# A change to a kernel

A Trainium2 kernel in raw Bass. Each change is traced through the code before it is run; then its result is given, and at the end why.

## The inputs

The reference program's inputs, by name, type and shape:

~~~text
L0_attn_x: float32 [8, 512, 128]
L0_attn_Wq: float32 [128, 1024]
L0_attn_bq: float32 [1024]
L0_attn_Wk: float32 [128, 64]
L0_attn_bk: float32 [64]
L0_attn_Wv: float32 [128, 64]
L0_attn_bv: float32 [64]
L0_attn_Wo: float32 [1024, 128]
L0_attn_bo: float32 [128]
L0_ffn_gate_w: float32 [128, 8]
L0_ffn_gate_b: float32 [8]
L0_ffn_w1: float32 [8, 128, 128]
L0_ffn_b1: float32 [8, 128]
L0_ffn_w2: float32 [8, 128, 128]
L0_ffn_b2: float32 [8, 128]
L0_ffn_w3: float32 [8, 128, 128]
L0_ffn_b3: float32 [8, 128]
~~~

## The kernel

This version passes the check below. Parts that the changes do not touch are left out, as marked.

~~~python
from contextlib import ExitStack
import concourse.bass as bass
from concourse import mybir
F32 = mybir.dt.float32
F32R = mybir.dt.float32r
ALU = mybir.AluOpType
ACT = mybir.ActivationFunctionType
AX = mybir.AxisListType
P = 128
EPS = 1e-5
def wait(engine, semaphore, value):
    if isinstance(value, int) and value <= 0:
        return
    engine.wait_ge(semaphore, value)
def at(start, count=1):
    return slice(start, start + count) if isinstance(start, int) else bass.ds(start, count)
def macaron_kernel(nc, x, Wq, bq, Wk, bk, Wv, bv, Wo, bo, gate_w, gate_b, w1, b1, w2, b2, w3, b3, out):
    B, S, D = x.shape
    E = gate_w.shape[1]
    DK = Wk.shape[1]
    H = Wq.shape[1] // DK
    TPB = S // P
    NT = B * TPB
    NCH = H * DK // P
    SLOT = 32
    GROUPS = B // TPB
    QUADS = H // TPB
    HPQ = H // QUADS
    STEPS = HPQ * TPB
    SCALE = float(DK) ** -0.5
    assert D == P and E == 8 and DK == 64 and TPB == 4 and HPQ == 4
    with ExitStack() as ctx:
        def sb(name, shape, dt=F32):
            return ctx.enter_context(nc.sbuf_tensor(name, shape, dt))
        def bank(name):
            return ctx.enter_context(nc.psum_tensor(name, [P, 512], F32))
        def sem(name):
            return ctx.enter_context(nc.semaphore(name))
# ... lines 39 to 73 left out
        VB = t2[:, 1, :].rearrange("p (j d) -> p j d", j=TPB)
# ... lines 75 to 80 left out
        wd = nc.dram_tensor("wd", [E, B, TPB, P], F32, kind="Internal").ap()
# ... lines 82 to 84 left out
        def small(k):
            return wb1[:, 5 + k // 2, 256 * (k % 2):256 * (k % 2 + 1)].rearrange("p (t e) -> p t e", e=E)
        pt, ta, tb, oh1, oh2, wtok = (small(k) for k in range(6))
        brow = wb1[0:ROWS, 4, 0:P]
        QA = sb("QA", [P, QUADS, HPQ, S], F32R)
        QB = sb("QB", [P, QUADS, HPQ, S], F32R)
        XA = sb("XA", [P, 2, S], F32R)
        KA = sb("KA", [P, S], F32R)
        KB = sb("KB", [P, S], F32R)
# ... lines 94 to 100 left out
        rzd = nc.dram_tensor("rzd", [2, 2, 2, S], F32, kind="Internal").ap()
        OT = sb("OT_xnT", [P, NCH, S])
        PT = picksT[:, :, :, :].rearrange("p u b t -> p (u b t)").rearrange("p (n s) -> p n s", s=S)
        PD = 4
# ... lines 105 to 111 left out
        OZ = wb1
        xh = QB[:, 0:2, :, :].rearrange("p u h s -> p (u h) s")
        xl = QB[:, 2:4, :, :].rearrange("p u h s -> p (u h) s")
        def xnT(f, b):
            return PT[:, b % PD, :] if f else OT[:, b, :]
# ... lines 117 to 141 left out
        def ffn_sems(f):
            names = ("xn_done", "xn_transposed", "xnT_ready", "logits_done", "gate_chain", "logits_biased",
                     "gate_exp", "probs_ready", "probs_transposed", "picked", "picks_transposed", "indT_ready",
                     "wT_ready", "wsum_done", "wd_written", "wb_loaded", "l1_done", "l2_done", "l3_done",
                     "relu1_done", "relu2_done", "l3_bank_free", "h1_high", "h1_ready", "h2_high", "h2_ready",
                     "x_low", "VB_zeroed", "v_chain", "v_ready", "v_transposed",
                     "VB_ready", "update_done", "x_updated")
            return {n: sem(f"f{f}_{n}") for n in names}
        F = [ffn_sems(0), ffn_sems(1)]
# ... lines 151 to 154 left out
        s_khi = sem("k_high")
        s_ksw, s_vhi, s_vsw = sem("keys_switched"), sem("values_high"), sem("values_switched")
        s_qhi = sem("q_high")
        s_qdup = sem("q_high_copied")
        s_s, s_max = sem("scores_for_max"), sem("max_done")
# ... lines 160 to 172 left out
        def x0_use(b, idx):
            return X0_START + X0_PER_B * b + idx
        def x1_use(b, idx):
            return X1_PER_B * b + idx
        def x0_of_q(b, i, ch):
            if i >= 2:
                return x0_use(b, 2 * (i - 2) + ch)
            if isinstance(b, int) and b == 0:
                return 1 + 3 * i + ch
            return x0_use(b - 1, 6 + 2 * i + ch)
        def x0_bank(use):
            if isinstance(use, int) and use < X0_START:
                return (X0, X1, psP[0], psO[1], psP[1], psO[0])[use]
            return X0
        def x0_of_k(b):
            return 0 if isinstance(b, int) and b == 0 else x0_use(b - 1, 4)
        def x0_of_v(b):
            return 3 if isinstance(b, int) and b == 0 else x0_use(b - 1, 5)
        def x1_of_xt(b):
            return 0 if isinstance(b, int) and b == 0 else x1_use(b - 1, 3)
        def x1_of_mt(b, i):
            first, last = (isinstance(b, int) and b == e for e in (0, B - 1))
            if i == 0:
                return 1 if first else x1_use(b - 1, 6)
            return x1_use(b, {1: 2 if first else 0, 2: 3 if last else 4, 3: 4 if last else 5}[i])
        def x1_of_op(b):
            return x1_use(b, 5) if isinstance(b, int) and b == B - 1 else x1_use(b + 1, 1)
        def x1_of_yt(b):
            return x1_use(b, 6) if isinstance(b, int) and b == B - 1 else x1_use(b + 1, 2)
        X1_ALL = X1_PER_B * B
        LAG = 3
        def side_steps(i, n, has_prev, has_next):
            todo = []
            if i or has_prev:
                if n == 6:
                    todo.append(("reciprocals", None))
            if i < 2 or has_next:
                qb, qi = (0, i + 2) if i < 2 else (1, i - 2)
                for ch, steps in ((0, (3, 4, 5, 6, 7)), (1, (7, 8, 9, 10, 15) if i == 1 else (8, 9, 10, 11, 15))):
                    if n == steps[0]:
                        todo.append(("q", (qb, qi, ch)))
                    if n == steps[1]:
                        todo.append(("q_high", (qb, qi, ch)))
                    if n in steps[2:4]:
                        todo.append(("q_low", (qb, qi, ch, steps.index(n) - 2)))
                    if n == steps[4]:
                        todo.append(("q_copy", (qb, qi, ch)))
            if i == 1 and has_next:
                todo += {7: [("x_normal", None)], 9: [("x_turn", None)], 10: [("x_turned", None)], 11: [("x_low", None)],
                         12: [("k", None)], 13: [("k_high", None)], 14: [("k_low", None)]}.get(n, [])
            if i == 2 and has_next:
                todo += {0: [("v", None)], 1: [("v_bias", None)]}.get(n, [])
            if i < QUADS - 1 or has_next:
                for k in range(STEPS):
                    if k * 13 // STEPS == n:
                        todo.append(("max", k))
                if n == 13:
                    todo.append(("max_row", None))
            if (i or has_prev) and n in (13, 14):
                todo.append(("scale", n - 13))
            if has_prev and i == 1:
                todo += {0: [("out", 0)], 1: [("out", 1)], 2: [("out", 2)], 3: [("out", 3)],
                         4: [("y_bias", None)], 6: [("y_back", None)], 7: [("add_y", None)]}.get(n, [])
            return todo
        def before(b, i, n, steps):
            if n >= steps:
                return b, i, n - steps
            return (b, i - 1, n - steps + STEPS) if i else (b - 1, QUADS - 1, n - steps + STEPS)
# ... lines 241 to 256 left out
        PARTS = [slice(0, NT // 2), slice(NT // 2, NT), slice(0, TPB), slice(TPB, NT), slice(0, NT - TPB), slice(NT - TPB, NT)]
        def bodies(engine, body):
            body(0, False, True)
            with engine.Fori(1, B - 1) as b:
                body(b, True, True)
            body(B - 1, True, False)
        @block.sync
        def _(sp):
            def load_x(b):
                sp.dma_start(xs[:, TPB * b:TPB * (b + 1), :], x[b].rearrange("(j p) d -> p j d", p=P)).then_inc(s_x[b], 16)
# ... lines 267 to 306 left out
            def place_max_row(b, i):
                wait(sp, s_x1d, x1_of_mt(b, i) + 1)
                sp.dma_start(QB[DK:DK + 1, i, :, :].rearrange("o h (j s) -> o (h j) s", j=TPB).bitcast(F32), mT.bitcast(F32)).then_inc(s_mrow, 16)
# ... lines 310 to 323 left out
            def attention():
                sp.wait_ge(s_wl, 4)
                sp.dma_start(wos[:, :, :], Wo.rearrange("(c p) n -> p c n", p=P)).then_inc(s_wo, 16)
                place_max_row(0, 0)
                def body(b, has_prev, has_next):
                    for i in range(QUADS):
                        if i:
                            send_sums(b, i - 1)
                        elif has_prev:
                            send_sums(b - 1, QUADS - 1)
                        if i + 1 < QUADS:
                            place_max_row(b, i + 1)
                        elif has_next:
                            place_max_row(b + 1, 0)
                bodies(sp, body)
# ... lines 339 to 347 left out
        def _(pool):
# ... lines 349 to 352 left out
            def q_copy(b, i, ch):
                wait(pool, s_qhi, 2 * (QUADS * b + i) + ch + 1)
                q = QA[0:DK, i, 2 * ch:2 * ch + 2, :].bitcast(F32)
                one = ones[0:DK, 0:1].unsqueeze(2).to_broadcast([DK, 2, S])
                pool.tensor_tensor(QB[0:DK, i, 2 * ch:2 * ch + 2, :], q, one, ALU.mult).then_inc(s_qdup, 1)
            def exp_low(b, i, n):
                N = STEPS * (QUADS * b + i) + n
                pool.wait_ge(s_exp, N + 1)
                pool.tensor_tensor(Pl[:, n % PD, :], PT[:, n % PD, :], Ph[:, n % PD, :].bitcast(F32), ALU.subtract
                                   ).then_inc(s_lop, 1)
            def xa_low(b):
                wait(pool, s_x1d, x1_of_xt(b) + 1)
                pool.tensor_tensor(XA[:, 1, :], xaT, XA[:, 0, :].bitcast(F32), ALU.subtract).then_inc(s_xal, 1)
            def weight_low(k):
                if k == 3:
                    pool.wait_ge(s_wh, 1)
                else:
                    pool.wait_ge(s_whd, k + 1)
                hi, lo = (wqhi[:, :], wqlo[:, :]) if k == 3 else (
                    t[:, k, :, :].rearrange("p e o -> p (e o)") for t in (whi, wlo))
                pool.tensor_tensor(lo, wraw[k], hi.bitcast(F32), ALU.subtract).then_inc(s_wl, 1)
            def gate(f):
                s = F[f]
                for stage, arg in gate_steps(f):
                    if stage == "turn":
                        if f == 1 and arg == B - 1:
                            pool.wait_ge(s_sc, QUADS * B)
                            pads()
                        pool.wait_ge(s["xnT_ready"], arg + 1)
                        pool.tensor_tensor(xl[:, arg, :], xnT(f, arg), xh[:, arg, :].bitcast(F32), ALU.subtract
                                           ).then_inc(s["x_low"], 1)
                    elif stage == "weights":
                        weight_low(arg)
            def pads():
                pool.memset(indp[:, :, :], 0.0)
                pool.memset(wp, 0.0).then_inc(s_pads, 1)
            def experts(f):
                s = F[f]
                def split2(e, m):
                    pool.wait_ge(s["h2_high"], m + 1)
                    pool.tensor_tensor(h2l[:, e % 2, :], t2[:, e % 2, :], h2h[:, e % 2, :].bitcast(F32), ALU.subtract
                                       ).then_inc(s["h2_ready"], 1)
                def body(b):
                    for e in range(E):
                        split2(e, E * b + e)
                with pool.Fori(0, B) as b:
                    body(b)
                pool.wait_ge(s["h2_ready"], B * E)
                pool.memset(VB, 0.0).then_inc(s["VB_zeroed"], 1)
            def add_update(b):
                pool.wait_ge(s_uc, b)
                xb = xs[:, TPB * b:TPB * (b + 1), :].rearrange("p j d -> p (j d)")
                pool.tensor_tensor(xb, xb, wb1[:, b - 1, :], ALU.add).then_inc(s_u, 1)
            def attention():
                for b in range(1, TPB - 1):
                    add_update(b)
                xa_low(0)
                for b in range(TPB - 1, B):
                    add_update(b)
                for i in range(2):
                    for ch in range(2):
                        q_copy(0, i, ch)
                def body(b, has_prev, has_next):
                    for i in range(QUADS):
                        for n in range(STEPS):
                            if n % TPB != TPB - 1:
                                exp_low(b, i, n)
                            for stage, arg in side_steps(i, n, has_prev, has_next):
                                if stage == "q_copy":
                                    q_copy(b + arg[0], *arg[1:])
                                elif stage == "x_low":
                                    xa_low(b + 1)
                bodies(pool, body)
            pool.wait_ge(s_bt, 1)
            pads()
            gate(0)
            experts(0)
            weight_low(3)
            attention()
            gate(1)
            experts(1)
        @block.tensor
        def _(pe):
            pe.wait_ge(s_id, 1)
            pe.wait_ge(s_rows, 16 * 7)
            pe.transpose(psP[0][:, 0:ROWS], brow[:, :], ident[0:ROWS, 0:ROWS]).then_inc(s_bt, 1)
            def product(out, layer, e, high, low):
                pe.matmul(out, whi[:, layer, e, :], high, start=True, stop=False)
                pe.matmul(out, whi[:, layer, e, :], low, start=False, stop=False)
                return pe.matmul(out, wlo[:, layer, e, :], high, start=False, stop=True)
            def layer1(s, e, m, b):
                wait(pe, s["relu1_done"], m - 1)
                product(psS[e % 2][:, :], 0, e, xh[:, at(b), :].rearrange("p o s -> p (o s)"),
                        xl[:, at(b), :].rearrange("p o s -> p (o s)")).then_inc(s["l1_done"], 1)
            def layer2(s, e, m):
                pe.wait_ge(s["h1_ready"], m + 1)
                wait(pe, s["relu2_done"], m - 1)
                product(psP[e % 2][:, :], 1, e, h1h[:, e % 2, :], h1l[:, e % 2, :]).then_inc(s["l2_done"], 1)
            def layer3(s, e, m):
                pe.wait_ge(s["h2_ready"], m + 1)
                pe.wait_ge(s["l3_bank_free"], m + 1)
                product(psO[e % 2][:, :], 2, e, h2h[:, e % 2, :], h2l[:, e % 2, :]).then_inc(s["l3_done"], 1)
            def gate(f):
                s = F[f]
                def turn_x(b):
                    pe.wait_ge(s["xn_done"], TPB * (b + 1))
                    wait(pe, s["xnT_ready"], b - 1)
                    for j in range(TPB):
                        mm = pe.transpose(psS[b % 2][:, P * j:P * (j + 1)], xn[:, b % 2, j, :], ident[:, :])
                    mm.then_inc(s["xn_transposed"], 1)
                def logits(b):
                    if f == 0 and b == 0:
                        pe.wait_ge(s_gb, 16 * (1 + TPB))
                    pe.wait_ge(s["xnT_ready"], b + 1)
                    q = b % TPB
                    pe.matmul(psO[b // TPB][SLOT * q:SLOT * (q + 1), :], gws[:, :], xnT(f, b), start=True, stop=True
                              ).then_inc(s["logits_done"], 1)
                pending = None
                for stage, arg in gate_steps(f):
                    if stage == "turn":
                        if f == 1 and arg == 0:
                            pe.wait_ge(s_oz, H * B)
                        turn_x(arg)
                        if pending is not None:
                            logits(pending)
                        pending = arg
                    elif pending is not None and stage in ("bias", "weights", "stats", "reciprocals"):
                        logits(pending)
                        pending = None
                    if stage == "probs":
                        pe.wait_ge(s["probs_ready"], arg + 1)
                        if f == 1 and arg == 1:
                            pe.wait_ge(s_x1d, X1_ALL)
                        for j in range(TPB):
                            mm = pe.transpose(psX[arg][:, P * j:P * (j + 1)], prs[:, arg, P * j:P * (j + 1)], ident[:, :])
                        mm.then_inc(s["probs_transposed"], 1)
                    elif stage == "picks":
                        pe.wait_ge(s["picked"], arg + 1)
                        if arg == 1:
                            pe.wait_ge(s["relu2_done"], 2)
                        elif f == 0:
                            pe.wait_ge(s_bc, 1)
                        for src, bank in ((indp, psX[arg]), (wp, psP[arg])):
                            for q in range(TPB):
                                b = TPB * arg + q
                                mm = pe.transpose(bank[:, P * q:P * (q + 1)],
                                                  src[:, TPB * b:TPB * (b + 1), :].rearrange("p t e -> p (t e)"), ident[:, :])
                            mm.then_inc(s["picks_transposed"], 1)
                    elif stage == "layer1":
                        if arg == 0:
                            pe.wait_ge(s["x_low"], 1)
                            if f == 0:
                                pe.wait_ge(s_wl, 1)
                        if arg < 2:
                            pe.wait_ge(s["xnT_ready"], B - 1 + arg)
                        layer1(s, arg, arg, 0)
                    elif stage == "layer2":
                        if f == 0:
                            pe.wait_ge(s_wl, 2)
                        if arg == 0:
                            pe.wait_ge(s["wT_ready"], 1)
                        layer2(s, arg, arg)
                    elif stage == "end_weigh":
                        for n in range(STEPS - LAG, STEPS):
                            weigh(B - 1, QUADS - 1, n)
                    elif stage == "out":
                        for k in arg:
                            out_proj(B - 1, k)
                    elif stage == "y_back":
                        y_back(B - 1)
                pe.wait_ge(s["indT_ready"], 1)
                pe.matmul(psX[0][:, 0:NT * E], ones[:, :], wtok[:, :, :].rearrange("p t e -> p (t e)"), start=True, stop=True
                          ).then_inc(s["picks_transposed"], 1)
            def experts(f):
                s = F[f]
                if f == 0:
                    pe.wait_ge(s_wl, 3)
                pe.wait_ge(s["x_low"], B)
                pe.wait_ge(s["wT_ready"], GROUPS)
                def body(b, has_next):
                    for e in range(E):
                        m = E * b + e
                        if e + 4 < E or has_next:
                            layer1(s, (e + 4) % E, m + 4, b if e + 4 < E else b + 1)
                        if e + 2 < E or has_next:
                            layer2(s, (e + 2) % E, m + 2)
                        layer3(s, e, m)
                body(0, True)
                with pe.Fori(1, B - 1) as b:
                    body(b, True)
                body(B - 1, False)
            def update(f):
                s = F[f]
                pe.wait_ge(s["v_ready"], 1)
                pe.wait_ge(s["wsum_done"], 1)
                pe.transpose(psX[0][:, 0:P], vrep[:, :, :].rearrange("p j e -> p (j e)"), ident[:, :]).then_inc(s["v_transposed"], 1)
                pe.wait_ge(s["VB_ready"], 1)
                for b in range(B - 3 if f == 0 else B):
                    apply_update(f, b)
            def apply_update(f, b):
                s = F[f]
                bank = update_banks[b % len(update_banks)]
                if f == 0 and b >= len(update_banks):
                    pe.wait_ge(s["x_updated"], 1)
                    wait(pe, s_uc, b - len(update_banks))
                elif f == 1:
                    wait(pe, s["x_updated"], b + 1 - len(update_banks))
                pe.matmul(bank[:, :], indT[:, b, :], VB.rearrange("p j d -> p (j d)"), start=True, stop=True
                          ).then_inc(s["update_done"], 1)
            def x_turn(b):
                pe.wait_ge(s_axn, b + 1)
                wait(pe, s_x1d, x1_of_xt(b))
                for j in range(TPB):
                    mm = pe.transpose(X1[:, P * j:P * (j + 1)], xn[:, 0, j, :], ident[:, :])
                mm.then_inc(s_x1f, 1)
            def k_proj(b):
                wait(pe, s_x1d, x1_of_xt(b) + 1)
                wait(pe, s_x0d, x0_of_k(b))
                pe.matmul(X0[:, :], wks[:, :], xaT, start=True, stop=True).then_inc(s_x0f, 1)
            def v_proj(b):
                bank = x0_bank(x0_of_v(b))
                if bank is X0:
                    wait(pe, s_x0d, x0_of_v(b))
                for j in range(TPB):
                    mm = pe.matmul(bank[:, DK * j:DK * (j + 1)], xaT[:, P * j:P * (j + 1)], wvs[:, :], start=True, stop=True)
                mm.then_inc(s_x0f, 1)
            def q_proj(b, i, ch):
                c = 2 * i + ch
                bank = x0_bank(x0_of_q(b, i, ch))
                if bank is X0:
                    wait(pe, s_x0d, x0_of_q(b, i, ch))
                if ch == 0:
                    pe.wait_ge(s_xal, b + 1)
                cols = slice(P * c, P * (c + 1))
                pe.matmul(bank[:, :], wqhi[:, cols], XA[:, 0, :], start=True, stop=False)
                pe.matmul(bank[:, :], wqhi[:, cols], XA[:, 1, :], start=False, stop=False)
                pe.matmul(bank[:, :], wqlo[:, cols], XA[:, 0, :], start=False, stop=True).then_inc(s_x0f, 1)
            def scores_for_max(b, i, k):
                g = QUADS * b + i
                if k in (0, STEPS // 2):
                    wait(pe, s_x0d, x0_of_q(b, i, 2 * k // STEPS) + 1)
                if k == 0:
                    if i == 0:
                        pe.wait_ge(s_khi, b + 1)
                wait(pe, s_max, STEPS * g + k - 1)
                h, j = k // TPB, k % TPB
                pe.matmul(psS[k % 2][:, :], QA[:, i, h, P * j:P * (j + 1)], (KAn if i == 0 else KA)[:, :], start=True, stop=True
                          ).then_inc(s_s, 1)
            def turn_max(b, i):
                pe.wait_ge(s_max, STEPS * (QUADS * b + i + 1))
                wait(pe, s_x1d, x1_of_mt(b, i))
                pe.transpose(X1[0:STEPS, 0:P], mx[:, i % 2, :], ident[:, :]).then_inc(s_x1f, 1)
            def scores(b, i, n):
                g = QUADS * b + i
                N = STEPS * g + n
                h, t = n // TPB, n % TPB
                if n == 0:
                    pe.wait_ge(s_mrow, 16 * (g + 1))
                    pe.wait_ge(s_qdup, 2 * (g + 1))
                    if i == 0:
                        pe.wait_ge(s_ksw, b + 1)
                wait(pe, s_exp, N - 1)
                ps = psP[n % 2][:, :]
                pe.matmul(ps, KA[:, P * t:P * (t + 1)], QA[:, i, h, :], start=True, stop=False)
                pe.matmul(ps, KB[:, P * t:P * (t + 1)], QB[:, i, h, :], start=False, stop=True).then_inc(s_st, 1)
            def weigh(b, i, n):
                N = STEPS * (QUADS * b + i) + n
                h, t = n // TPB, n % TPB
                if t == 0:
                    wait(pe, s_oz, HPQ * (QUADS * b + i) + h - 1)
                if n == 0 and i == 0:
                    pe.wait_ge(s_vsw, b + 1)
                    if isinstance(b, int) and b == 0:
                        pe.wait_ge(s_x0d, X0_START)
                if t == TPB - 1:
                    wait(pe, s_lod, HPQ * (QUADS * b + i) + h + 1)
                else:
                    wait(pe, s_lop, (TPB - 1) * (HPQ * (QUADS * b + i) + h) + t + 1)
                vh, vl = (v[:, t, h % 2:h % 2 + 2, :].rearrange("p u d -> p (u d)") for v in (Vh, Vl))
                ps = psO[h % 2][:, :]
                pe.matmul(ps, vh, Ph[:, n % PD, :], start=(t == 0), stop=False)
                pe.matmul(ps, vl, Ph[:, n % PD, :], start=False, stop=False)
                pe.matmul(ps, vh, Pl[:, n % PD, :], start=False, stop=(t == TPB - 1)).then_inc(s_pv, 1)
            def out_proj(b, k):
                if k == 0:
                    wait(pe, s_x1d, x1_of_op(b))
                    pe.wait_ge(s_wo, 16)
                pe.wait_ge(s_sc, QUADS * b + k + 1)
                for c in (2 * k, 2 * k + 1):
                    mm = pe.matmul(X1[:, :], wos[:, c, :], OT[:, c, :], start=(c == 0), stop=(c == NCH - 1))
                if c == NCH - 1:
                    mm.then_inc(s_x1f, 1)
            def y_back(b):
                wait(pe, s_x1d, x1_of_yt(b))
                for j in range(TPB):
                    mm = pe.transpose(X1[:, P * j:P * (j + 1)], yT[:, P * j:P * (j + 1)], ident[:, :])
                mm.then_inc(s_x1f, 1)
            def attention():
                pe.wait_ge(s_wa, 16 * 4)
                x_turn(0)
                apply_update(0, B - 3)
                apply_update(0, B - 2)
                k_proj(0)
                apply_update(0, B - 1)
                pe.wait_ge(s_wl, 4)
                q_proj(0, 0, 0)
                pe.wait_ge(s_uc, B - 1)
                q_proj(0, 0, 1)
                for k in range(STEPS):
                    scores_for_max(0, 0, k)
                    if k == 1:
                        q_proj(0, 1, 0)
                    elif k == 3:
                        v_proj(0)
                    elif k == 5:
                        q_proj(0, 1, 1)
                turn_max(0, 0)
                def body(b, has_prev, has_next):
                    for i in range(QUADS):
                        for n in range(STEPS):
                            late = before(b, i, n, LAG) if n >= LAG or i or has_prev else None
                            if late and n == 0:
                                weigh(*late)
                            scores(b, i, n)
                            if n and ("max_row", None) in side_steps(i, n - 1, has_prev, has_next):
                                turn_max(*((b, i + 1) if i + 1 < QUADS else (b + 1, 0)))
                            for stage, arg in side_steps(i, n, has_prev, has_next):
                                nb, ni = (b, i + 1) if i + 1 < QUADS else (b + 1, 0)
                                if stage == "out":
                                    out_proj(b - 1, arg)
                                elif stage == "y_back":
                                    y_back(b - 1)
                                elif stage == "q":
                                    q_proj(b + arg[0], arg[1], arg[2])
                                elif stage == "x_turn":
                                    x_turn(b + 1)
                                elif stage == "k":
                                    k_proj(b + 1)
                                elif stage == "v":
                                    v_proj(b + 1)
                                elif stage == "max":
                                    scores_for_max(nb, ni, arg)
                            if late and n:
                                weigh(*late)
                bodies(pe, body)
            gate(0)
            experts(0)
            update(0)
            attention()
            gate(1)
            experts(1)
            update(1)
        @block.scalar
        def _(act):
            def relu1(s, e, m):
                act.wait_ge(s["l1_done"], m + 1)
                wait(act, s["h1_ready"], m - 1)
                act.activation(t1[:, e % 2, :], psS[e % 2][:, :], ACT.Relu, bias=bcol[:, R_B1 + e:R_B1 + e + 1]
                               ).then_inc(s["relu1_done"], 1)
            def relu2(s, e, m):
                act.wait_ge(s["l2_done"], m + 1)
                wait(act, s["h2_ready"], m - 1)
                act.activation(t2[:, e % 2, :], psP[e % 2][:, :], ACT.Relu, bias=bcol[:, R_B2 + e:R_B2 + e + 1]
                               ).then_inc(s["relu2_done"], 1)
                wait(act, s["l3_done"], m - 1)
                act.wait_ge(s["relu2_done"], m + 1)
                act.copy(h2h[:, e % 2, :], t2[:, e % 2, :]).then_inc(s["h2_high"], 1)
            def wq_high():
                act.copy(wqhi[:, :], wraw[3]).then_inc(s_wh, 1)
            def root(k):
                act.wait_ge(s_var, k + 1)
                act.activation(std[:, PARTS[k]], var[:, PARTS[k]], ACT.Sqrt).then_inc(s_std, 1)
            def gate(f):
                s = F[f]
                for stage, arg in gate_steps(f):
                    if stage == "turn":
                        act.wait_ge(s["xn_transposed"], arg + 1)
                        if f == 1:
                            wait(act, s["x_low"], arg - PD + 1)
                            wait(act, s["logits_done"], arg - PD + 1)
                        act.copy(xh[:, arg, :], psS[arg % 2][:, :])
                        act.copy(xnT(f, arg), psS[arg % 2][:, :]).then_inc(s["xnT_ready"], 1)
                    elif stage == "picks":
                        if f == 0:
                            act.wait_ge(s_wl, 2)
                        else:
                            act.wait_ge(s["x_low"], B - 1 + arg)
                        act.wait_ge(s["picks_transposed"], 2 * arg + 2)
                        act.copy(wT[:, TPB * arg:TPB * (arg + 1), :].rearrange("p b t -> p (b t)"), psP[arg][:, :]
                                 ).then_inc(s["wT_ready"], 1)
                    elif stage == "layer1":
                        if arg == 0:
                            act.wait_ge(s["xn_transposed"], B)
                        relu1(s, arg, arg)
                    elif stage == "layer2":
                        if f == 0 and arg == 0:
                            act.wait_ge(s_wl, 3)
                        relu2(s, arg, arg)
                    elif stage == "root":
                        root(arg)
                        if f == 0 and arg == 0:
                            act.wait_ge(s_bt, 1)
                            act.copy(bcol[:, :], psP[0][:, 0:ROWS]).then_inc(s_bc, 1)
                    elif stage == "exp":
                        act.wait_ge(s["logits_biased"], arg + 1)
                        act.activation(prs[:, arg, :], lgs, ACT.Exp, bias=gst[:, arg, 0:1], accum_out=gst[:, arg, 1:2]
                                       ).then_inc(s["gate_exp"], 1)
                    elif stage == "end_head":
                        take_head(B - 1, QUADS - 1, HPQ - 1)
                    elif stage == "y_bias":
                        y_bias(B - 1)
            def experts(f):
                s = F[f]
                def body(b, has_next):
                    for e in range(E):
                        m = E * b + e
                        if e + 4 < E or has_next:
                            relu1(s, (e + 4) % E, m + 4)
                        if e + 2 < E or has_next:
                            relu2(s, (e + 2) % E, m + 2)
                body(0, True)
                with act.Fori(1, B - 1) as b:
                    body(b, True)
                body(B - 1, False)
            def x_turned(b):
                wait(act, s_x1f, x1_of_xt(b) + 1)
                if not (isinstance(b, int) and b == 0):
                    act.wait_ge(s_x0f, x0_of_q(b - 1, QUADS - 1, 1) + 1)
                act.copy(XA[:, 0, :], X1[:, :])
                act.copy(xaT, X1[:, :]).then_inc(s_x1d, 1)
            def k_high(b):
                wait(act, s_x0f, x0_of_k(b) + 1)
                wait(act, s_ksw, b)
                if not (isinstance(b, int) and b == 0):
                    act.wait_ge(s_s, STEPS * (QUADS * (b - 1) + 1))
                act.activation(KAn[:, :], X0[:, :], ACT.Identity, bias=bcol[:, R_BK:R_BK + 1]).then_inc(s_khi, 1)
            def q_high(b, i, ch):
                c = 2 * i + ch
                wait(act, s_x0f, x0_of_q(b, i, ch) + 1)
                wait(act, s_st, STEPS * (QUADS * b + i - QUADS + 1))
                bank = x0_bank(x0_of_q(b, i, ch))
                for r in range(2):
                    ins = act.activation(QA[0:DK, i, 2 * ch + r, :], bank[DK * r:DK * (r + 1), :], ACT.Identity,
                                         bias=bcol[DK * r:DK * (r + 1), R_BQ + c:R_BQ + c + 1])
                ins.then_inc(s_qhi, 1)
            def exponent(b, i, n):
                N = STEPS * (QUADS * b + i) + n
                act.wait_ge(s_st, N + 1)
                wait(act, s_pv, N - PD + 1)
                act.activation(PT[:, n % PD, :], psP[n % 2][:, :], ACT.Exp, scale=SCALE)
                act.activation(Ph[:, n % PD, :], psP[n % 2][:, :], ACT.Exp, scale=SCALE).then_inc(s_exp, 1)
            def take_head(b, i, h):
                act.wait_ge(s_pv, TPB * (H * b + HPQ * i + h + 1))
                wait(act, s_sc, QUADS * b + i - 1)
                act.copy(OZ[:, HPQ * (i % 2) + h, :], psO[h % 2][:, :]).then_inc(s_oz, 1)
            def y_bias(b):
                wait(act, s_x1f, x1_of_op(b) + 1)
                act.activation(yT, X1[:, :], ACT.Identity, bias=bcol[:, R_BO:R_BO + 1]).then_inc(s_x1d, 1)
            def copy_update(b):
                act.wait_ge(F[0]["update_done"], b + 1)
                act.copy(wb1[:, b - 1, :], update_banks[b % len(update_banks)][:, :]).then_inc(s_uc, 1)
            def attention():
                copy_update(1)
                root(2)
                for b in range(2, B - 3):
                    copy_update(b)
                x_turned(0)
                copy_update(B - 3)
                copy_update(B - 2)
                k_high(0)
                copy_update(B - 1)
                for i in range(2):
                    for ch in range(2):
                        q_high(0, i, ch)
                root(3)
                def body(b, has_prev, has_next):
                    for i in range(QUADS):
                        for n in range(STEPS):
                            exponent(b, i, n)
                            for stage, arg in side_steps(i, n, has_prev, has_next):
                                if stage == "q_high":
                                    q_high(b + arg[0], *arg[1:])
                                elif stage == "x_turned":
                                    x_turned(b + 1)
                                elif stage == "k_high":
                                    k_high(b + 1)
                                elif stage == "y_bias":
                                    y_bias(b - 1)
                            if n % TPB == LAG and (n > LAG or i or has_prev):
                                hb, hi, hn = before(b, i, n, LAG + 1)
                                take_head(hb, hi, hn // TPB)
                bodies(act, body)
            gate(0)
            experts(0)
            wq_high()
            attention()
            gate(1)
            experts(1)
        @block.vector
        def _(dve):
            for t in (gws, gbc, vrep):
                dve.memset(t[tuple(slice(None) for _ in t.shape)], 0.0)
            dve.memset(ones[:, :], 1.0)
            for e in range(E):
                dve.memset(prio[:, e:e + 1], float(E - e))
            dve.memset(lgs, 0.0)
            dve.memset(prs[0:1, 0, :], -1.0).then_inc(s_zero, 1)
            dve.wait_ge(s_zero, 1)
            dve.tensor_copy(Vh[:, :, 1, :], ones[:, 0:DK].unsqueeze(1).to_broadcast([P, TPB, DK]))
            dve.tensor_copy(Vl[:, :, 1, :], lgs[:, 0:DK].unsqueeze(1).to_broadcast([P, TPB, DK]))
            dve.tensor_copy(KB[DK:P, :], lgs[DK:P, :]).then_inc(s_zero, 1)
            dve.wait_ge(s_zero, 2)
            dve.tensor_copy(KB[DK:DK + 1, :], prs[0:1, 0, :]).then_inc(s_zero, 1)
            ln_count = [0]
            def ln_link(ins):
                ln_count[0] += 1
                ins.then_inc(s_ln, 1)
                dve.wait_ge(s_ln, ln_count[0])
            def tile_stats(b):
                for j in range(TPB):
                    ins = dve.bn_stats(stats[:, at(TPB * b + j), :].rearrange("p o k -> p (o k)"),
                                       xs[:, at(TPB * b + j), :].rearrange("p o d -> p (o d)"))
                return ins
            def moments(k):
                t = PARTS[k]
                ln_link(dve.tensor_tensor(mean[:, t], stats[:, t, 1], stats[:, t, 4], ALU.add))
                ln_link(dve.tensor_tensor(mdif[:, t], stats[:, t, 1], stats[:, t, 4], ALU.subtract))
                ln_link(dve.tensor_tensor(var[:, t], stats[:, t, 2], stats[:, t, 5], ALU.add))
                ln_link(dve.tensor_tensor(sq[:, t], mdif[:, t], mdif[:, t], ALU.mult))
                ln_link(dve.tensor_scalar(var[:, t], var[:, t], 1.0 / D, EPS, ALU.mult, ALU.add))
                ln_link(dve.tensor_scalar(mean[:, t], mean[:, t], 0.5, None, ALU.mult))
                dve.scalar_tensor_tensor(out=var[:, t], in0=sq[:, t], scalar=0.25, in1=var[:, t], op0=ALU.mult, op1=ALU.add
                                         ).then_inc(s_var, 1)
            def split1(s, e, m):
                dve.wait_ge(s["relu1_done"], m + 1)
                wait(dve, s["l2_done"], m - 1)
                dve.tensor_copy(h1h[:, e % 2, :], t1[:, e % 2, :]).then_inc(s["h1_high"], 1)
                dve.wait_ge(s["h1_high"], m + 1)
                dve.tensor_tensor(h1l[:, e % 2, :], t1[:, e % 2, :], h1h[:, e % 2, :].bitcast(F32), ALU.subtract
                                  ).then_inc(s["h1_ready"], 1)
            def invert(k):
                dve.wait_ge(s_std, k + 1)
                ln_link(dve.reciprocal(rstd[:, PARTS[k]], std[:, PARTS[k]]))
            def gate(f):
                s = F[f]
                count = [0]
                def link(ins):
                    count[0] += 1
                    ins.then_inc(s["gate_chain"], 1)
                    dve.wait_ge(s["gate_chain"], count[0])
                def normal(b):
                    wait(dve, s["xn_transposed"], b - 1)
                    for j in range(TPB):
                        t = TPB * b + j
                        dve.tensor_scalar(xn[:, b % 2, j, :], xs[:, t, :], mean[:, t:t + 1], rstd[:, t:t + 1],
                                          ALU.subtract, ALU.mult).then_inc(s["xn_done"], 1)
                def bias(g):
                    dve.wait_ge(s["logits_done"], TPB * (g + 1))
                    wait(dve, s["gate_exp"], g)
                    if f == 0 and g == 0:
                        dve.wait_ge(s_gb, 16 * (1 + TPB))
                    link(dve.tensor_scalar(lgs, psO[g][:, :], gbc[:, 0:1], None, ALU.add))
                    dve.tensor_reduce(gst[:, g, 0:1], lgs, AX.X, ALU.max, negate=True).then_inc(s["logits_biased"], 1)
                def probs(g):
                    dve.wait_ge(s["gate_exp"], g + 1)
                    link(dve.reciprocal(gst[:, g, 2:3], gst[:, g, 1:2]))
                    dve.tensor_scalar(prs[:, g, :], prs[:, g, :], gst[:, g, 2:3], None, ALU.mult).then_inc(s["probs_ready"], 1)
# ... lines 920 to 944 left out
                for stage, arg in gate_steps(f):
# ... lines 946 to 951 left out
                    elif stage == "moments":
                        if f == 0 or arg == 5:
                            ins.then_inc(s_stats, 1)
                            dve.wait_ge(s_stats, {0: 1, 1: 2, 5: 5}[arg])
# ... lines 956 to 992 left out
            def experts(f):
# ... lines 994 to 1000 left out
                def body(b, slot, last):
                    for e in range(E):
                        if e + 4 < E or not last:
                            split1(s, (e + 4) % E, E * b + e + 4)
                        if isinstance(b, int) and b == 0:
# ... lines 1006 to 1024 left out
                def link(ins):
                    count[0] += 1
                    ins.then_inc(s["v_chain"], 1)
                    dve.wait_ge(s["v_chain"], count[0])
# ... lines 1029 to 1044 left out
            def x_normal(b):
                wait(dve, s_x1f, 0 if isinstance(b, int) and b == 0 else x1_of_xt(b - 1) + 1)
                for j in range(TPB):
                    t = at(TPB * b + j)
                    ins = dve.tensor_scalar(xn[:, 0, j, :], xs[:, t, :].rearrange("p o d -> p (o d)"), mean[:, t], rstd[:, t],
                                            ALU.subtract, ALU.mult)
                ins.then_inc(s_axn, 1)
            def k_low(b):
                dve.wait_ge(s_khi, b + 1)
                dve.scalar_tensor_tensor(out=KBn, in0=X0[0:DK, :], scalar=bcol[0:DK, R_BK:R_BK + 1], in1=KAn[0:DK, :],
                                         op0=ALU.add, op1=ALU.subtract).then_inc(s_x0d, 1)
            def v_bias(b):
                wait(dve, s_x0f, x0_of_v(b) + 1)
                wait(dve, s_vsw, b)
                dve.tensor_tensor(Vn, x0_bank(x0_of_v(b))[:, 0:TPB * DK].rearrange("p (j d) -> p j d", j=TPB),
                                  bvb[:, :].unsqueeze(1).to_broadcast([P, TPB, DK]), ALU.add).then_inc(s_x0d, 1)
            def q_low(b, i, ch, r):
                c = 2 * i + ch
                wait(dve, s_qhi, 2 * (QUADS * b + i) + ch + 1)
                rows = slice(DK * r, DK * (r + 1))
                ins = dve.scalar_tensor_tensor(out=QA[DK:2 * DK, i, 2 * ch + r, :], in0=x0_bank(x0_of_q(b, i, ch))[rows, :],
                                               scalar=bcol[rows, R_BQ + c:R_BQ + c + 1], in1=QA[0:DK, i, 2 * ch + r, :],
                                               op0=ALU.add, op1=ALU.subtract)
                if r == 1:
                    ins.then_inc(s_x0d, 1)
            def row_max(b, i, k):
                dve.wait_ge(s_s, STEPS * (QUADS * b + i) + k + 1)
                dve.tensor_reduce(mx[:, i % 2, k:k + 1], psS[k % 2][:, :], AX.X, ALU.max).then_inc(s_max, 1)
            def max_turned(b, i):
                wait(dve, s_x1f, x1_of_mt(b, i) + 1)
                wait(dve, s_mrow, 16 * (QUADS * b + i))
                dve.tensor_copy(mT, X1[0:STEPS, 0:P]).then_inc(s_x1d, 1)
            def switch_keys(b):
                wait(dve, s_st, H * TPB * b)
                wait(dve, s_x0d, x0_of_k(b) + 1)
                dve.tensor_copy(KA[:, :], KAn[:, :])
                dve.tensor_copy(KB[0:DK, :], KBn).then_inc(s_ksw, 1)
            def switch_values(b):
                wait(dve, s_pv, H * TPB * b)
                wait(dve, s_x0d, x0_of_v(b) + 1)
                for u in (0, 2):
                    ins = dve.tensor_copy(Vh[:, :, u, :], Vn)
                ins.then_inc(s_vhi, 1)
                dve.wait_ge(s_vhi, b + 1)
                for u in (0, 2):
                    ins = dve.tensor_tensor(Vl[:, :, u, :], Vn, Vh[:, :, u, :].bitcast(F32), ALU.subtract)
                ins.then_inc(s_vsw, 1)
            def exp_low(b, i, n):
                g = QUADS * b + i
                dve.wait_ge(s_exp, STEPS * g + n + 1)
                dve.tensor_tensor(Pl[:, n % PD, :], PT[:, n % PD, :], Ph[:, n % PD, :].bitcast(F32), ALU.subtract
                                  ).then_inc(s_lod, 1)
            def reciprocals(b, i):
                g = QUADS * b + i
                wait(dve, s_zc, 16 * HPQ * (g + 1))
                wait(dve, s_rzd, 16 * g)
                dve.reciprocal(rc, zc).then_inc(s_rc, 1)
            def scale(b, i, par):
                g = QUADS * b + i
                slot = HPQ * (i % 2)
                if par == 0:
                    wait(dve, s_rzb, 32 * (g + 1))
                    if i == 0 and not (isinstance(b, int) and b == 0):
                        dve.wait_ge(s_x1f, x1_of_op(b - 1) + 1)
                rows = slice(DK * par, DK * (par + 1))
                ins = dve.tensor_tensor(OT[rows, 2 * i:2 * i + 2, :], OZ[rows, slot + par:slot + HPQ:2, :], rzb[rows, :, :],
                                        ALU.mult)
                if par == 1:
                    ins.then_inc(s_sc, 1)
            def add_y(b):
                wait(dve, s_x1f, x1_of_yt(b) + 1)
                xb = xs[:, at(TPB * b, TPB), :]
                dve.tensor_tensor(xb, xb, X1[:, :].rearrange("p (j d) -> p j d", j=TPB), ALU.add).then_inc(s_x1d, 1)
            def attention():
# ... lines 1119 to 1124 left out
                def updated_stats(b):
                    dve.wait_ge(s_u, b)
                    return tile_stats(b)
# ... lines 1128 to 1155 left out
                switch_values(0)
                def body(b, has_prev, has_next):
                    for i in range(QUADS):
                        for n in range(STEPS):
                            if n % TPB == 0 and (n or i or has_prev):
                                exp_low(*before(b, i, n, 1))
                            if i == 0 and n == LAG and has_prev:
                                switch_values(b)
                            for stage, arg in side_steps(i, n, has_prev, has_next):
                                nb, ni = (b, i + 1) if i + 1 < QUADS else (b + 1, 0)
                                pb, pi = (b, i - 1) if i else (b - 1, QUADS - 1)
# ... lines 1167 to 1182 left out
                                elif stage == "max_row":
                                    max_turned(nb, ni)
                                    if i == 1 and has_prev:
                                        tile_stats(b - 1)
                    if has_next:
                        switch_keys(b + 1)
                bodies(dve, body)
# ... lines 1190 to 1196 left out
_INS = ["L0_attn_x", "L0_attn_Wq", "L0_attn_bq", "L0_attn_Wk", "L0_attn_bk", "L0_attn_Wv", "L0_attn_bv", "L0_attn_Wo",
        "L0_attn_bo", "L0_ffn_gate_w", "L0_ffn_gate_b", "L0_ffn_w1", "L0_ffn_b1", "L0_ffn_w2", "L0_ffn_b2", "L0_ffn_w3",
        "L0_ffn_b3"]
def kernel(**inputs):
# ... lines 1201 to 1206 left out
    for name in _INS:
        a = _np.ascontiguousarray(inputs[name])
        arrays[f"in_{name}"] = a
        args.append(nc.dram_tensor(f"in_{name}", a.shape, _mybir.dt.from_np(a.dtype), kind="ExternalInput").ap())
    shape = inputs["L0_attn_x"].shape
    args.append(nc.dram_tensor("out_0", shape, _mybir.dt.float32, kind="ExternalOutput").ap())
# ... lines 1213 to 1216 left out
~~~

## The check

Each version is built for the chip and then run in the instruction-level simulator with its race detector on. The run must end, and the outputs must be finite and agree with the reference within bounds. A version can fail by a data race, a semaphore race, a deadlock, NaN or inf, wrong values, a read of memory that it has not written, or a refusal by the build. The simulator fills memory that was never written with NaN and refuses most reads of bytes that still belong to an earlier tile.

## Change 1, to the kernel above

~~~diff
--- before.py
+++ after.py
@@ -594,6 +594,8 @@
                 if k == 0:
                     if i == 0:
                         pe.wait_ge(s_khi, b + 1)
+                    elif i == 1:
+                        pe.wait_ge(s_ksw, b + 1)
                 wait(pe, s_max, STEPS * g + k - 1)
                 h, j = k // TPB, k % TPB
                 pe.matmul(psS[k % 2][:, :], QA[:, i, h, P * j:P * (j + 1)], (KAn if i == 0 else KA)[:, :], start=True, stop=True
@@ -673,7 +675,8 @@
                             late = before(b, i, n, LAG) if n >= LAG or i or has_prev else None
                             if late and n == 0:
                                 weigh(*late)
-                            scores(b, i, n)
+                            if n:
+                                scores(b, i, n)
                             if n and ("max_row", None) in side_steps(i, n - 1, has_prev, has_next):
                                 turn_max(*((b, i + 1) if i + 1 < QUADS else (b + 1, 0)))
                             for stage, arg in side_steps(i, n, has_prev, has_next):
@@ -692,6 +695,10 @@
                                     v_proj(b + 1)
                                 elif stage == "max":
                                     scores_for_max(nb, ni, arg)
+                                    if n == 0 and arg == 0:
+                                        scores(b, i, n)
+                            if n == 0 and not (i < QUADS - 1 or has_next):
+                                scores(b, i, n)
                             if late and n:
                                 weigh(*late)
                 bodies(pe, body)
~~~

### Trace

1. The diff, hunk by hunk.
 - Hunk 1: `scores_for_max` gains `pe.wait_ge(s_ksw, b + 1)` at k=0, i=1. It touches semaphore `s_ksw` and guards `KA`.
 - Hunk 2: `scores(b, i, n)` keeps its old place only for n≥1. It reads KA, KB, QA, QB, writes psP[n%2] and increments s_st.
 - Hunk 3: the n=0 call moves to just after `scores_for_max(nb, ni, 0)`, or after the side steps where there is no next group.

2. Is n=0 issued exactly once? `k * 13 // STEPS == n` gives k=0 (0) and k=1 (13//16=0) at n=0. The nested call fires only for arg 0, hence once. For b=B-1, i=3 the max steps are absent under `i < QUADS - 1 or has_next`; the fallback tests its exact negation. Every (b,i) gets one n=0 call before n=1, so the s_st numbering N+1 holds. QB is sliced `2:4`, and QUADS=4, H=16 fit the code.

3. New PE order at n=0: late weigh, v_proj(b+1) if i=2, scores_for_max(k=0), scores(0), scores_for_max(k=1), then out_proj if i=1 and has_prev. k=0 and v_proj have moved ahead of the waits on s_mrow, s_qdup, s_ksw and s_exp.

4. Which K tensor does the moved read take? For ni=1 it is KA, written by `switch_keys(b)`. Formerly scores(b,0,0) waited on s_ksw b+1 first. Now the added wait does so at i=0, where nb=b: value 1 at b=0, b+1 in the loop, B at the end. For ni=2 and 3 the same PE queue passed that wait earlier. For ni=0 KAn is read under `pe.wait_ge(s_khi, b + 1)`, with b being the next batch. KA is safe.

5. QA for the next group: `wait(pe, s_x0d, x0_of_q(...) + 1)` at k=0 and k=8. At b=0, ni=1 it is 1+3+0+1=5. q_low waits on s_qhi before its own read, so both halves of QA are covered. No s_qdup is needed, since QB is not read here.

6. PSUM. psS[0] at k=0 of group G is guarded by s_max ≥ 16G-1, so row_max k=14 of the preceding group is finished. psP[0] was q(0,0,1)'s prologue bank (use 2); scores_for_max(0,0,8) waited s_x0d ≥ 3 before. psP[1] was use 4, q(0,1,0); scores(0,0,1) follows the s_x0d ≥ 5 wait at n=0. Later banks keep `wait(pe, s_exp, N - 1)`. No conflict appears.

7. Can the earlier blocking deadlock? At (b,0,0), PE awaits s_ksw b+1. DVE posts it at the end of body b-1, after `wait(dve, s_st, H * TPB * b)`: 256 at b=1, met by scores(0,3,15), already issued. DVE's remaining work there, exp_low at n=12 and scale at 13 and 14, needs only earlier exponents and heads. For b=0, the prologue DVE lines are partly left out; scores(0,0,0) already needed s_ksw 1 and the PE needed s_x0d 5 before scores(0,0,1). For q_low(0,1,0) to follow scores(0,0,0), DVE would have to wait on that product before its body; the printed body begins after `switch_values(0)`, and the ACT queue runs all four prologue q_high calls before any exponent. That points to no cycle.

8. The s_max wait at k=0 asks 16G-1, while `turn_max` at n=14 of the prior step already asked for all 16G. No added stall. At i=3, s_khi b+2 comes from k_high(b+1) at i=1, n=13: earlier. At i=2, v_proj waits for k_low, run by DVE at i=1, n=14, which needs no score of step i=2.

9. Does anyone infer the n=0 score from s_s or s_x0f? s_s is read by row_max, which writes mx[ni%2]; its former reader, turn_max of two groups back, came earlier in the PE queue. k_high's s_s wait guards only KAn reads. v_bias writes Vn under s_vsw, independent of scores. q_high uses s_st itself: for q(b+1,0) it asks 16(4b+1), and scores_for_max of that old group still precedes its scores. By the Trainium skill's TensorE page, matmuls start and finish in program order, so s_st still covers those reads too.

10. Accumulation: scores(0) is a closed start/stop pair in psP[0]; the moved product is a single one in psS[0]. The pending weigh group lies in psO, another bank, so the has_written clearing described by the Trainium skill's PSUM page does not reach it.

11. X1 users (turn_max, out_proj, y_back, x_turn) keep their mutual order, so s_x1f numbering stands.

12. Weighing: no fault was found. The riskiest access is the KA read by scores_for_max(b,1,0) ahead of scores(b,0,0); the added `pe.wait_ge(s_ksw, b + 1)` closes it. The unseen DVE prologue leaves a small doubt. The forecast is a pass.

Verdict before the run: it passes the check (chance of passing: 92 in 100).

### Result

The version passed the check.

## Why change 1 passed

A near version failed with a data race:

~~~text
RaceCondition: Single-core race (core 0)
READ(KA) without proper synchronization with prior op WRITE(KA) which is DVE instruction #550, but this READ is only synchronized with DVE instructions through #546.
Prior Instruction I-7583 : DVE TensorCopy wait:S[x0_drained]>=11 out=[dt.float32r@KA_set:[[512, 128], [1, 512]]] in=[dt.float32r@KAn_set:[[512, 128], [1, 512]]] 
[cut]
~~~

From that version to this one:

~~~diff
--- before.py
+++ after.py
@@ -595,4 +595,6 @@
                     if i == 0:
                         pe.wait_ge(s_khi, b + 1)
+                    elif i == 1:
+                        pe.wait_ge(s_ksw, b + 1)
                 wait(pe, s_max, STEPS * g + k - 1)
                 h, j = k // TPB, k % TPB
~~~

The riskiest effect is on `KA`. `scores(b, i, n)` for n = 0 and i = 0 holds `pe.wait_ge(s_ksw, b + 1)`, and at i = 0 `scores_for_max(b, 1, 0)`, which reads `KA`, now comes before it on the PE queue. The added `elif i == 1:` branch puts the same wait before that read. For i = 2 and 3 the queue has already passed it. For i = 0 the read is of `KAn`, under `s_khi`.

The near version lacks only those two lines. Its message names a read of `KA` not ordered after a DVE TensorCopy from `KAn` to `KA` that waits for `x0_drained` >= 11. That copy is likely `switch_keys(1)` at the end of body 0, and the reader likely `scores_for_max(1, 1, 0)`; the reader is not printed. The read was ordered only through DVE #546, while the copy is #550. The older waits on `s_x0d`, `s_khi` and `s_max` do not cover that copy. In the original kernel `scores(b, 0, 0)` came first and its `s_ksw` wait protected the read.

The rule, that a cross-engine read must wait on the writer's completion, comes from the message and from the Trainium skill's architecture overview: the engines run in parallel and synchronize only through semaphores.

On a chip. No chip run of this version is shown, and a pass in the simulator leaves that open.

The trace in hindsight. The forecast was right. Step 4 decided it: it found the moved `KA` read and the wait that covers it, and the near run confirms that this wait is needed.

Step 7 is false in "DVE's remaining work there, exp_low at n=12 and scale at 13 and 14, needs only earlier exponents and heads". With has_next, i = 3 also runs `row_max` for k = 15 at n = 12 (15*13//16 = 12) and `max_turned` at n = 13. These need `scores_for_max` and the `turn_max` that PE issues at n = 14. Both precede `scores(0, 3, 15)`, so no cycle follows. Step 7 also gives the `s_st` wait at b = 1 as 256. `H * TPB * b` is 16 * 4 * 1 = 64, which is the count that `scores(0, 3, 15)` brings `s_st` to, so the conclusion of that sentence still holds.

Step 7's prologue argument rested on left-out DVE lines. The pass settles that doubt about a deadlock in the simulator.

To carry over. When an instruction that carries a semaphore wait is moved behind another on the same queue, list what the overtaking instruction reads and check that each writer's wait still precedes it, especially at the first group after a buffer switch.
